# A change to a kernel

A Trainium2 kernel in raw Bass. Each change is traced through the code before it is run; then its result is given, and at the end why.

## The inputs

The reference program's inputs, by name, type and shape:

~~~text
L0_attn_u: float32 [2, 2048, 512]
L0_attn_W_in: float32 [1160, 512]
L0_attn_conv_w: float32 [640, 1, 4]
L0_attn_conv_b: float32 [640]
L0_attn_W_out: float32 [512, 512]
L0_attn_A_log: float32 [8]
L0_attn_D_param: float32 [8]
L0_attn_dt_bias: float32 [8]
L0_ffn_W_up: float32 [2048, 512]
L0_ffn_W_gate: float32 [2048, 512]
L0_ffn_W_down: float32 [512, 2048]
~~~

## The kernel

This version passes the check below. Parts that the changes do not touch are left out, as marked.

~~~python
from contextlib import ExitStack
import concourse.bass as bass
from concourse import mybir
F32 = mybir.dt.float32
F16 = mybir.dt.float16
F8 = mybir.dt.float8e4
ALU = mybir.AluOpType
ACT = mybir.ActivationFunctionType
AX = mybir.AxisListType
P = 128
B, L, D, E = 2, 2048, 512, 2048
H, N, HD = 8, 64, 64
KD, KE = D // P, E // P
TG = 512
CH = TG // P
NG = B * L // TG
GB = NG // B
NCONV = (D + 2 * N) // P
TAPS = 4
DTW = 32
W_IN = 2 * D + 2 * N + H
# ... lines 22 to 24 left out
HT, HE, HK = TG // 2, D // 2, KE // 2
AS = 2.0 ** 7
A_MIN = -200.0
def macaron_kernel(nc, u, w_up, w_gate, w_down, w_in, w_out, conv_w, conv_b, head_par, out):
    top = ExitStack()
    def sb(ctx, name, shape, dt=F32):
        return ctx.enter_context(nc.sbuf_tensor(name, shape, dt))
    def ps(ctx, name, shape, dt=F32):
# ... lines 33 to 35 left out
    def sems(ctx, name, n):
        return [sem(ctx, f"{name}{i}") for i in range(n)]
    with top:
        xa = sb(top, "xa", [P, 3, CH, D])
        spare = sb(top, "spare", [P, 20 * D])
# ... lines 41 to 46 left out
        wd = sb(top, "wd", [P, 7, HK, HE], F8)
        xn = sb(top, "xn", [P, CH, D])
# ... lines 49 to 51 left out
        ident = sb(top, "ident", [P, P])
# ... lines 53 to 60 left out
        for n in (KD * W_IN, KD * D, NCONV * TAPS, NCONV, 3 * H, D // 2, D // 2, N, P, P, P // 2, KD):
# ... lines 62 to 72 left out
        def after(n):
            return n + 1
        def start_counts(eng, counting, head_start=()):
            ahead = dict(head_start)
# ... lines 77 to 82 stand in the diff
            ctx = ExitStack()
            with ctx:
                h = sb(ctx, tag + "h", [P, 2, 4, HT])
                sums = [behind.rearrange("p (s t) -> p s t", s=4), spare[:, 7680:8704].rearrange("p (s t) -> p s t", s=4)]
# ... lines 87 to 92 left out
                up_ps = [ps(ctx, f"{tag}up_ps{i}", [P, TG]) for i in range(2)]
                gate_ps = [ps(ctx, f"{tag}gate_ps{i}", [P, TG]) for i in range(2)]
                down_ps = ps(ctx, tag + "down_ps", [P, 4 * HE])
# ... lines 96 to 98 left out
                A_ps, B_ps, C_ps, E_ps, G_ps = up_ps, gate_ps[0], gate_ps[1], tr_ps[0], tr_ps[1]
# ... lines 100 to 111 left out
                hid_done = sems(ctx, tag + "hid_done", 2)
                sum_step = sem(ctx, tag + "sum_step")
                hhi_done = sem(ctx, tag + "hhi_done")
                hla_done = sems(ctx, tag + "hla_done", 2)
                hlo_done = sems(ctx, tag + "hlo_done", 2)
                down_done = sem(ctx, tag + "down_done")
                res_done = sem(ctx, tag + "res_done")
                sp_free = sem(ctx, tag + "sp_free")
                pe_free = sem(ctx, tag + "pe_free")
                x_in = sem(ctx, tag + "x_in")
                x_out = rows_out if first else sem(ctx, tag + "x_out")
# ... lines 123 to 132 left out
                if first:
                    ones = sb(ctx, "ones", [P, P])
                    raw_u = spare[:, 0:16 * D]
                    flat_hi, flat_lo = (v[:, :, :, :].rearrange("p k s t -> p (k s t)") for v in (hhi, hlo))
                    raw_d = [flat_lo[:, 5 * 7 * HT:5 * 7 * HT + 4096].bitcast(F32), xn[:, :, :].rearrange("p c d -> p (c d)"),
                             spare[:, 16 * D:20 * D], xa[:, 2, :, :].rearrange("p c d -> p (c d)")]
# ... lines 139 to 145 stand in the diff
                    nhalf = sb(ctx, "nhalf", [P, 3])
                    rscale = sb(ctx, "rscale", [P, 1])
                    prod = sb(ctx, "prod", [P, 2])
                    warm = sb(ctx, "warm", [P, 1])
                    const_done = sem(ctx, "const_done")
                    xn_done = sem(ctx, "xn_done")
# ... lines 152 to 158 stand in the diff
                    up_done = sem(ctx, "up_done")
                    sum_done = sem(ctx, "sum_done")
                    sc_done = sem(ctx, "sc_done")
                    mask_done = sem(ctx, "mask_done")
                    t_done = sem(ctx, "t_done")
                done_before = ()
                if first:
# ... lines 166 to 172 stand in the diff
                def raw_q(w, q):
                    if w == 2:
                        return raw_d[q]
                    at = q if w == 0 else 3 - q
                    return (raw_u, raw_g)[w][:, at * 2048:(at + 1) * 2048]
                TERNARY = ([(0, 0, 0, P), (0, 2, 0, P), (0, 0, P, 256), (0, 2, P, 256), (0, 0, 256, 512)]
                           + [(1, 0, 0, P), (1, 2, 0, P), (1, 0, P, 256), (1, 2, P, 256)]
                           + [(0, 2, 256, 512), (1, 0, 256, 512), (1, 2, 256, 512)]
                           + [(w, q, n, n + 256) for n in (0, 256) for q in (1, 3) for w in (0, 1)]
# ... lines 182 to 188 stand in the diff
                def sign_at(n):
                    return SIGNED.index(n)
                def pieces_after(i):
                    n = T_EARLY + sum(T_AFTER[:i])
                    return range(n, n + T_AFTER[i])
                def piece(n):
                    w, q, e0, e1 = TERNARY[n]
                    src = raw_q(w, q).rearrange("p (k e) -> p k e", k=4)[:, :, e0:e1]
                    if w < 2:
                        dst = (wu, wg)[w][:, :, q * 512 + e0:q * 512 + e1]
                    elif (q // 2, e0) == (0, HE):
                        dst = b12[:, 4 * q:4 * q + 4, :]
                    else:
                        dst = wd[:, {(0, 0): 0, (1, 0): 1, (1, HE): 2}[q // 2, e0], 4 * (q % 2):4 * (q % 2) + 4, :]
# ... lines 203 to 206 left out
                    return w, m[:, 0:4 * (e1 - e0)].rearrange("p (k e) -> p k e", k=4), src, dst
                def first_tr(k):
                    return (*tr_ps, *gate_ps)[k]
                def scale_bank(w):
                    return gate_ps[1][:, 0:PARTIAL[1]] if w == 1 else down_ps[:, 0:PARTIAL[w]]
                def first_up(i):
                    return down_ps[:, D * (i - 2):D * (i - 1)] if i in (2, 3) else up_ps[i % 2][:, :]
# ... lines 214 to 219 left out
                PRODUCT = dict(P1=(0, 1, ((0, 0), (0, 1), (1, 0), (1, 1))), P2=(1, 0, ((0, 0),)), P3=(2, 6, ((0, 1),)),
                               P4=(3, 2, ((1, 0),)), P5=(4, 3, ((0, 1), (1, 1))), P6=(5, 4, ((0, 1), (1, 0), (1, 1))),
                               P7=(6, 5, ((1, 0), (1, 1))))
                ORDER = ("P2", "P1", "P3", "P5", "P7", "P6", "P4")
                T_ORDER = ("P5", "P7", "P6", "P4")
                STEPS = [sum(len(PRODUCT[name][2]) for name in ORDER[:j + 1]) for j in range(7)]
                def down_at(g, name):
                    return after(7 * g + 1 + ORDER.index(name))
                def down_tile(t):
                    return after(t + 1 if t < CH - 1 else 7)
                def res_at(g, k):
                    return after(STEPS[-1] * g + k)
                BANK = (0, 1, 2, 0, 1, 0, 1)
                def bank(name):
                    n = BANK[ORDER.index(name)]
                    return up_ps[0][:, :] if n == 2 else down_ps[:, D * n:D * (n + 1)]
# ... lines 236 to 239 left out
                def product_at(g, name, p):
                    if name in ("P1", "P5", "P2") and p:
                        name, p = name + "n", p - 1
                    if p == 0:
                        n = ("P1", "P1n", "P5", "P6", "P2", "P7", "P3", "P5n", "P4", "P2n").index(name)
                    elif p < HK - 1:
                        n = 3 + 7 * p + ("P6", "P1n", "P7", "P3", "P5n", "P4", "P2n").index(name)
                    else:
                        n = 3 + 7 * p + ("P6", "P7", "P3", "P4").index(name)
# ... lines 249 to 254 left out
                def pair_sums_start(eng, ops, g, p):
# ... lines 256 to 262 left out
                    elif p:
# ... lines 264 to 266 left out
                    ops.tensor_tensor(S1, A21, A22, ALU.add).then_inc(sum_step, 1)
# ... lines 268 to 278 left out
                with nc.Block() as block:
                    @block.sync
                    def _(sp):
                        def turn_sums(g):
                            sp.wait_ge(rh_done, after(6 * (g - NC) + 6))
                            sp.wait_ge(rl_done, after(2 * (g - NC) + 2))
                            if g > NC:
                                sp.wait_ge(p_done, product_at(g - 1, "P4", HK - 1))
                            sp.sem_inc(sp_free, 1)
# ... lines 288 to 314 stand in the diff
                            if first and g + 1 == NG - 1:
                                sp.wait_ge(st_turned, 32 * (NG - NC))
# ... lines 317 to 329 stand in the diff
                        if first:
                            nc.gpsimd.memset(ones[:, :], 1.0).then_inc(const_done, 1)
                            nc.gpsimd.memset(neg_half[:, :], -0.5).then_inc(const_done, 1)
                            pool.wait_ge(const_done, 1)
                            nc.gpsimd.affine_select(out=ident[:, :], in_=ones[:, :], compare_op=ALU.is_equal, fill=0.0,
# ... lines 335 to 341 left out
                        def low_parts(g, p, part, src_sums):
                            pool.wait_ge(hhi_done, after(2 * (HK * g + p) + part + 1))
                            n = at_first(p)
                            for a, b, src in (((0, n, h[:, p % 2, 0:n, :]),), ((n, 3, h[:, p % 2, n:3, :]), (3, 7, src_sums)))[part]:
                                if a < b:
                                    last = nc.gpsimd.tensor_tensor(hlo[:, p, a:b, :], src, hhi[:, p, a:b, :], ALU.subtract)
                            last.then_inc((hla_done, hlo_done)[part][p % 2], 1)
                        def t_sums(a, b):
                            B11, B21, B22, T4, T1, T2, T3 = (wd[:, i, :, :] for i in range(7))
                            for n in range(a, b):
# ... lines 352 to 356 left out
                                at = slice(n % 4 * 2, n % 4 * 2 + 2)
                                nc.gpsimd.tensor_tensor(dst[:, at, :], x[:, at, :], y[:, at, :], ALU.subtract, saturate=False)\
                                  .then_inc(t_done, 1)
                        def s_sum(i):
                            which, n = i % 8 // 2, i // 8 + i % 2 * 2
                            at = slice(n * E // 4, (n + 1) * E // 4)
                            S1, S2, S3, S4 = (ws[:, k, :, at] for k in range(4))
                            A11, A12, A21, A22 = wu[:, 0:2, at], wu[:, 2:4, at], wg[:, 0:2, at], wg[:, 2:4, at]
# ... lines 365 to 368 left out
                            dst, a, b, op = ((S1, A21, A22, ALU.add), (S2, S1, A11, ALU.subtract),
# ... lines 370 to 403 left out
                        if first:
# ... lines 405 to 409 left out
                        with pool.Fori(NC + first, NG - 2) as g:
                            seven(g, g + 2)
                        seven(NG - 2, None)
                        seven(NG - 1, NG if first else None)
                    @block.scalar
# ... lines 415 to 427 stand in the diff
                              .then_inc(xhi_done, 1)
                        def sign(n):
                            w, m, src, dst = piece(n)
                            j = sign_at(n)
# ... lines 432 to 434 left out
                            elif j == 1:
# ... lines 436 to 439 left out
                            nc.scalar.activation(m, src, ACT.Sign, bias=half[:, w:w + 1]).then_inc(sign_done, 1)
# ... lines 441 to 443 left out
                        def rows_high(g, c):
# ... lines 445 to 447 left out
                            if first and g < NC + 2 and c == 0:
                                act.wait_ge(tern_done, N_TERN)
                            to = rows[g % 2][0][:, c, :, :]
                            for dst, src, step in ((to[:, 2:4, :], two(tr_ps[1][:, :]), 5), (to[:, 0:2, :], two(tr_ps[0][:, :]), 6),
                                                   (to[:, 4:7, :], tst[:, 1:4, :], 6)):
                                act.wait_ge(ln_step, after(6 * n + step))
                                nc.scalar.activation(dst, src, ACT.Copy, scale=XS).then_inc(rh_done, 1)
                        def silu(g, i):
                            acc = up_ps[i % 2][:, :]
                            if first:
# ... lines 458 to 463 left out
                            nc.scalar.activation(halves(i, i // 2 % 2), two(acc), ACT.Silu,
                                                 scale=silu_scale[:, 0:1]).then_inc(sil_done, 1)
                        if first:
                            act.wait_ge(const_done, 1)
# ... lines 468 to 485 stand in the diff
                        def hid_high(g, p):
                            for half in range(2):
                                act.wait_ge(hid_done[half], after(HK * g + p + 1))
# ... lines 489 to 495 left out
                        def direct_group():
# ... lines 497 to 502 left out
                            for i in range(KE):
# ... lines 504 to 509 left out
                                if i in (4, 6, 8):
                                    abs_sum(2, {4: 0, 6: 2, 8: 3}[i])
# ... lines 512 to 543 left out
                        def copy_u2(g, p):
                            act.wait_ge(p_done, product_at(g, "P6", p))
# ... lines 546 to 552 left out
                        def seven(g):
# ... lines 554 to 570 left out
                            if g + 2 < NG:
                                for c in range(2):
                                    rows_high(g + 2, c)
                            if first and g == NG - 1:
# ... lines 575 to 583 left out
                    def _(dve):
# ... lines 585 to 587 left out
                        def stats(g, c):
                            if c == 0:
                                dve.wait_ge(x_in, 16 * (g + 1) if first else 16 * max(g, 2))
                            nc.vector.bn_stats(stat[:, c, :], xa[:, slot(g), c, :]).then_inc(stat_done, 1)
# ... lines 592 to 641 left out
                        def hidden(g, i):
# ... lines 643 to 645 left out
                            at = halves(i, i // 2 % 2)
                            nc.vector.scalar_tensor_tensor(at, at, hid_scale[:, 0:1], two(gate_ps[i % 2][:, :]),
                                                           ALU.mult, ALU.mult).then_inc(hid_done[i % 2], 1)
                        def add_product(g, name):
                            j = ORDER.index(name)
                            dve.wait_ge(down_done, down_at(g, name))
                            for n, (row, column) in enumerate(PRODUCT[name][2]):
                                if n == 0 and j:
                                    dve.wait_ge(res_done, res_at(g, STEPS[j - 1]))
                                dst = xa[:, slot(g), 2 * row:2 * row + 2, HE * column:HE * (column + 1)]
                                src = bank(name).rearrange("p (m d) -> p m d", m=2)
                                nc.vector.scalar_tensor_tensor(dst, src, out_scale[:, 0:1], dst, ALU.mult, ALU.add)\
                                  .then_inc(res_done, 1)
# ... lines 659 to 706 left out
                        def add_tile(t):
                            done = (0, 1, 2, STEPS[2], STEPS[-1])
                            dve.wait_ge(down_done, down_tile(t))
                            if t:
                                dve.wait_ge(res_done, after(done[t]))
                            dst = xa[:, 0, t, :]
                            nc.vector.scalar_tensor_tensor(dst, down_ps[:, D * (t % 2):D * (t % 2 + 1)], out_scale[:, 0:1],
                                                           dst, ALU.mult, ALU.add).then_inc(res_done, done[t + 1] - done[t])
# ... lines 715 to 736 left out
                        def up_sum(g, p):
# ... lines 738 to 740 left out
                            nc.vector.tensor_tensor(B_ps[:, :], B_ps[:, :], p5_sb, ALU.add).then_inc(u4_done, 1)
                        def gate_sum(g, p):
                            dve.wait_ge(p_done, product_at(g, "P7", p))
                            nc.vector.tensor_tensor(G_ps[:, :], C_ps[:, :], p5_sb, ALU.add).then_inc(c22_done, 1)
                        def hidden_second(g, p):
                            dve.wait_ge(sil_done, after(KE * g + 2 * p + 2))
                            dve.wait_ge(c22_done, after(pair_of(g, p) + 1))
                            at = h[:, p % 2, 2:4, :]
                            nc.vector.scalar_tensor_tensor(at, at, hid_scale[:, 0:1], two(G_ps[:, :]), ALU.mult, ALU.mult)\
                              .then_inc(hid_done[1], 1)
                        def hidden_first(g, p):
                            dve.wait_ge(p_done, product_at(g, "P4", p))
                            dve.wait_ge(sil_done, after(KE * g + 2 * p + 1))
                            at = h[:, p % 2, 0:2, :]
                            nc.vector.scalar_tensor_tensor(at, at, hid_scale[:, 0:1], two(C_ps[:, :]), ALU.mult, ALU.mult)\
                              .then_inc(hid_done[0], 1)
                        def seven(g):
                            ln = g + 2 if g + 2 < NG else NG if first and g == NG - 1 else None
# ... lines 759 to 772 left out
                        if first:
                            dve.wait_ge(x_in, 16)
# ... lines 775 to 778 left out
                            normalize(0, xn)
                        steps = [0]
                        def step(ins):
                            steps[0] += 1
# ... lines 783 to 792 stand in the diff
                                                    apply_absolute_value=True).then_inc(abs_half_done, 1)
                        def weight_scale(w):
                            dve.wait_ge(sum_done, w + 1)
                            step(nc.vector.tensor_reduce(total[:, w:w + 1], scale_bank(w), AX.X, ALU.add))
                            for dst, by in ((half, 0.5), (nhalf, -0.5)):
# ... lines 798 to 800 left out
                                nc.vector.tensor_scalar(dst[:, w:w + 1], total[:, w:w + 1], by / (D * E), by * Q_EPS,
                                                        ALU.mult, ALU.add).then_inc(sc_done, 1)
                            dve.wait_ge(sc_done, steps[0])
                        def whole_scale(w):
                            step(nc.vector.tensor_scalar(scale[:, w:w + 1], total[:, w:w + 1], 1.0 / (D * E), Q_EPS,
                                                         ALU.mult, ALU.add))
                        def mask(n):
                            w, m, src, dst = piece(n)
                            nc.vector.tensor_scalar(m, src, nhalf[:, w:w + 1], None, ALU.is_lt).then_inc(mask_done, 1)
                        def combine(n):
                            w, m, src, dst = piece(n)
                            if w == 2 and TERNARY[n][1:3] == (0, HE):
                                dve.wait_ge(tern_done, n)
                            if n in OWN:
                                dve.wait_ge(mask_done, OWN.index(n) + 1)
                            else:
                                dve.wait_ge(sign_done, sign_at(n) + 1)
                            nc.vector.scalar_tensor_tensor(dst, src, half[:, w:w + 1], m, ALU.is_gt,
# ... lines 819 to 830 left out
                        if first:
# ... lines 832 to 858 left out
                        for g in range(NC, NG):
                            seven(g)
                    @block.tensor
                    def _(pe):
                        start_counts(pe, [ug_done, down_done, p_done]
                                     + ([tr_done] if first else []), done_before)
                        def transposes(n, k):
                            if k == 0:
                                pe.wait_ge(xn_done, after(n + 1))
                                if n:
                                    pe.wait_ge(c5_done, after(pair_of(NG, 0)))
                                    pe.wait_ge(hid_done[1], after(HK * NG))
                            if n:
                                pe.wait_ge(xlo_done[k % 2], after(2 * n + k // 2))
                            to = tr_ps[k % 2] if n else first_tr(k)
                            for c in range(CH):
                                last = nc.tensor.transpose(to[:, c * P:(c + 1) * P],
                                                           xn[:, c, k * P:(k + 1) * P], ident[:, :])
# ... lines 877 to 882 left out
                        def up_or_gate(i, which, k0=0, k1=KD, acc=None):
# ... lines 884 to 886 left out
                            if first:
                                pe.wait_ge(tern_done, 1 + max(n for n, (v, q, e0, e1) in enumerate(TERNARY)
# ... lines 889 to 895 left out
                        def product(g, name, m, p0=0, p1=HK):
                            weight, kind, _ = PRODUCT[name]
                            j = ORDER.index(name)
                            if m == 0 and p0 == 0:
                                if BANK[j] == 2:
                                    pe.wait_ge(sil_done, after(KE * (g + 1) - 1))
                                else:
                                    before = [k for k in range(j) if BANK[k] == BANK[j]]
                                    pe.wait_ge(res_done, res_at(g, STEPS[before[-1]] if before else 0))
# ... lines 905 to 911 left out
                            if first and m == 0 and p0 == 0:
                                pe.wait_ge(tern_done, N_TERN)
                                if name in T_ORDER:
                                    pe.wait_ge(t_done, 4 + 4 * T_ORDER.index(name))
                            at = bank(name)[:, m * HE:(m + 1) * HE]
# ... lines 917 to 936 left out
                        def down_tile_of(t, p0, p1):
                            if p0 == 0 and t > 1:
                                pe.wait_ge(res_done, after(t - 1))
# ... lines 940 to 944 left out
                            for p in range(p0, p1):
                                for upper in range(2):
                                    kind = 2 * (t // 2) + 1 - upper
                                    for part in (hhi, hlo):
                                        for j in range(2):
                                            w = (b12 if j else wd[:, 0, :, :], wd[:, 2 if j else 1, :, :])[upper]
                                            at = D * (t % 2) + HE * j
# ... lines 952 to 975 left out
                        SEVEN = dict(P1=(wu[:, 0:2, :], 0), P2=(wu[:, 2:4, :], 1), P3=(ws[:, 3, :, :], 4), P4=(wg[:, 2:4, :], 6),
                                     P5=(ws[:, 0, :, :], 2), P6=(ws[:, 1, :, :], 5), P7=(ws[:, 2, :, :], 3))
                        def of_pair(p, name, acc, fresh):
                            w, o = SEVEN[name]
                            pe.sem_inc(pe_free, 1)
                            for j, e in enumerate((p + HK, p)):
# ... lines 982 to 988 left out
                        def p1(g, p):
                            n = pair_of(g, p)
                            if p == 0:
                                pe.wait_ge(st_turned, 32 * (g - NC + 1))
                                pe.wait_ge(res_done, res_at(g - 1, STEPS[ORDER.index("P3")]))
# ... lines 994 to 1003 left out
                        def p6(g, p):
                            pe.wait_ge(u1_done, after(pair_of(g, p) + 1))
                            of_pair(p, "P6", B_ps, False).then_inc(p_done, 1)
# ... lines 1007 to 1015 left out
                        def seven(g):
                            FILL = 5
                            if first:
# ... lines 1019 to 1022 left out
                            for p in range(HK):
# ... lines 1024 to 1026 left out
                                elif p < HK - 1:
# ... lines 1028 to 1030 left out
                                if first and p == HK // 2:
# ... lines 1032 to 1039 left out
                                if p < HK - 1:
                                    p2(g, p + 1)
                            down(g, FILL)
                        if first:
# ... lines 1044 to 1060 stand in the diff
                            last.then_inc(up_done, 1)
                            up_or_gate(1, 0).then_inc(up_done, 1)
                            up_or_gate(2, 0, acc=first_up(2)).then_inc(up_done, 1)
                            up_or_gate(3, 0, 0, KD // 2, first_up(3))
# ... lines 1065 to 1075 left out
                        with pe.Fori(NC, NG) as g:
                            seven(g)
                        if first:
                            for k in range(KD):
                                transposes(1, k)
        def ssm_part():
            ctx = ExitStack()
            with ctx:
# ... lines 1084 to 1101 left out
                dtx = sb(ctx, "s_dtx", [P, D])
                dtxe = sb(ctx, "s_dtxe", [P, D])
# ... lines 1104 to 1118 left out
                turn = ps(ctx, "s_turn", [P, D])
                mix = ps(ctx, "s_mix", [P, 2 * D])
                bc = mix[:, 0:2 * P]
                y_ps = mix[:, D // 2:D // 2 + D].rearrange("p (k i) -> p k i", k=KD)
                st_ps = mix[:, 3 * D // 2:2 * D]
                out_ps = ps(ctx, "s_out", [P, D])
                x_in = sem(ctx, "s_x_in")
# ... lines 1126 to 1131 left out
                wide_free = sems(ctx, "s_wide_free", 2)
# ... lines 1133 to 1145 left out
                abs_done = sem(ctx, "s_abs_done")
# ... lines 1147 to 1168 left out
                res_done = sem(ctx, "s_res_done")
# ... lines 1170 to 1178 left out
                W_TR, W_BC, W_DTA, W_ALL = (0, 1, 2, 3), 4, 5, 16
                CONV = (4, 0, 1, 2, 3)
                FIRST, LAST, BEHIND = (0, 0), (GB - 1, 1), (GB, 0)
# ... lines 1182 to 1201 left out
                def cols(c):
# ... lines 1203 to 1222 left out
                with nc.Block() as block:
                    @block.sync
                    def _(sp):
                        def move_c(f):
                            n = order(f)
                            sp.wait_ge(xc_done, after(NCONV * n + 1))
                            for dst in (cz[half(0), f[1], :], cc[half(0), f[1], :], cc[half(1), f[1], :]):
                                sp.dma_start(dst, xc[N:2 * N, f[1], 4, :]).then_inc(cc_in, 16)
                        def load(f):
                            sp.wait_ge(xn_done, after(order(f)))
                            sp.dma_start(xa[:, 2, :, :], out_v[:, bass.ds(tile(f, 0), CH), :]).then_inc(x_in, 16)
                        def load_chunk(f, c):
                            sp.dma_start(xa[:, 0, c, :], out_v[:, bass.ds(tile(f, c), 1), :]).then_inc(r_in, 16)
                        def store_chunk(g, c):
                            q = CH * order(g) + c
                            sp.wait_ge(res_done, after(q + 1))
                            sp.dma_start(out_v[:, bass.ds(tile(g, c), 1), :], xa[:, 0, c, :]).then_inc(chunks_out, 16)
# ... lines 1240 to 1243 left out
                        sp.wait_ge(rows_out, 16 * NG)
                        sp.wait_ge(set_done, N_SET)
                        move_c(FIRST)
                        def group(g, front, ahead):
# ... lines 1248 to 1251 left out
                            for c in range(CH):
                                store_chunk(g, c)
                                if front is not None:
                                    sp.wait_ge(chunks_out, 16 * (CH * order(g) + c + 1))
                                    load_chunk(front, c)
                        all_groups(sp, group)
                        sp.wait_ge(cc_in, 48 * NG)
                    @block.gpsimd
                    def _(pool):
# ... lines 1261 to 1326 left out
                    def _(act):
                        start_counts(act, [*wide_free, pad_done, xc_done, exp_done, lx_done, ecb_done], done_before)
                        def copy_transposed(f, k):
                            bank, _ = wide_use(f, W_TR[k])
# ... lines 1331 to 1338 left out
                        def conv_start(f, i):
                            b, blk, n = f[1], CONV[i], NCONV * order(f) + i
                            bank, _ = wide_use(f, w_conv(f, i))
# ... lines 1342 to 1354 left out
                        def gate(f, i):
                            bank, _ = wide_use(f, w_z(f, i))
# ... lines 1357 to 1362 left out
                        def copy_dta(f, g):
                            bank, _ = wide_use(f, W_DTA)
# ... lines 1365 to 1368 left out
                        def softplus_exp(f):
                            act.wait_ge(abs_done, after(order(f) + 1))
                            nc.scalar.activation(sp_t[:, 1, :], sp_t[:, 0, :], ACT.Exp).then_inc(exp_done, 1)
                        def decays(f):
                            bank, _ = wide_use(f, w_dec(f))
# ... lines 1374 to 1434 left out
                    def _(dve):
# ... lines 1436 to 1438 left out
                        def stats(f):
                            dve.wait_ge(x_in, 16 * order(f))
                            for c in range(CH):
                                nc.vector.bn_stats(stat[:, c, :], xa[:, 2, c, :]).then_inc(stat_done, 1)
                        def variance(f):
# ... lines 1444 to 1447 left out
                            nc.vector.tensor_scalar(var[:, :], mv[:, :, 1], LN_EPS, None, ALU.add).then_inc(var_done, 1)
# ... lines 1449 to 1455 left out
                        def low_parts(k0, k1):
                            for k in range(k0, k1):
                                bank, _ = wide_use(BEHIND, k)
# ... lines 1459 to 1461 left out
                        def taps(f, i):
# ... lines 1463 to 1465 left out
                            for t in range(TAPS - 1):
                                if t:
                                    dve.wait_ge(tap_done, after((TAPS - 1) * n + t))
                                nc.vector.scalar_tensor_tensor(xc[:, b, blk, :], xpad[:, t:t + TG], cvw[:, blk, t:t + 1],
                                                               xc[:, b, blk, :], ALU.mult, ALU.add).then_inc(tap_done, 1)
                        def softplus_start(f):
                            bank, _ = wide_use(f, w_dt(f))
                            dve.wait_ge(dt_in, after(order(f) + 1))
                            nc.vector.tensor_reduce(dtv[:, :].rearrange("p (c h) -> p c h", h=H),
                                                    wide[bank][:, :].rearrange("p (c s n) -> p c n s", c=CH, n=DTW)[:, :, 0:H, :],
                                                    AX.X, ALU.add).then_inc(wide_free[bank], 1)
                            taken(dve, f, w_dt(f))
                            at = dtv[:, :].rearrange("p (c h) -> p c h", h=H)
# ... lines 1479 to 1481 left out
                            nc.vector.scalar_tensor_tensor(sp_t[:, 0, :], dtv[:, :], -1.0, dtv[:, :], ALU.mult, ALU.min)\
                              .then_inc(abs_done, 1)
# ... lines 1484 to 1515 left out
                        def residual(g, c):
# ... lines 1517 to 1519 left out
                            nc.vector.tensor_tensor(xa[:, 0, c, :], xa[:, 0, c, :], out_ps[:, :], ALU.add)\
                              .then_inc(res_done, 1)
                        def group(g, front, ahead):
                            b = g[1]
                            for c in range(CH):
# ... lines 1525 to 1553 left out
                                nc.vector.tensor_tensor(yv[:, :, :], y_ps, dx[:, :, :], ALU.add).then_inc(y1_done, 1)
# ... lines 1555 to 1575 left out
                                if not final(g, c):
                                    dve.wait_ge(st_done, after(q + 1))
                                    dve.wait_ge(s1_done, after(q + 1))
                                    nc.vector.tensor_tensor(state[b], state[b], st_ps, ALU.add).then_inc(s2_done, 1)
# ... lines 1580 to 1608 left out
                    def _(pe):
# ... lines 1610 to 1693 left out
                        def chunk_start(g, c):
# ... lines 1695 to 1701 left out
                            nc.tensor.transpose(bc[:, P:2 * P], xc[:, b, 4, cols(c)], ident[:, :]).then_inc(bc_done, 1)
# ... lines 1703 to 1738 left out
                        def project_out(g, c):
                            q = CH * order(g) + c
                            pe.wait_ge(y4_done, after(q + 1))
                            pe.wait_ge(res_done, after(q))
# ... lines 1743 to 1838 left out
~~~

## The check

Each version is built for the chip and then run in the instruction-level simulator with its race detector on. The run must end, and the outputs must be finite and agree with the reference within bounds. A version can fail by a data race, a semaphore race, a deadlock, NaN or inf, wrong values, a read of memory that it has not written, or a refusal by the build. The simulator fills memory that was never written with NaN and refuses most reads of bytes that still belong to an earlier tile.

## Change 1, to the kernel above

~~~diff
--- before.py
+++ after.py
@@ -77,6 +77,7 @@
             for s in counting:
                 eng.sem_inc(s, 1 + ahead.get(s, 0))
         out_v = out.rearrange("(t p) d -> p t d", p=P)
+        out_p = out.rearrange("(g p c) d -> g p (c d)", p=P, c=CH)
         def by_tile(ap):
             return ap.rearrange("p (c t) -> p c t", c=CH)
         def ffn_part(tag, first):
@@ -139,7 +140,7 @@
                     masks = [flat_hi[:, 49 * HT:49 * HT + 1024], flat_lo[:, 51 * HT:51 * HT + 1024]]
                     b12 = wd[:, 3, :, :]
                     raw_g = late[:, :]
-                    wsum = sb(ctx, "wsum", [P, 3, 6])
+                    wsum = sb(ctx, "wsum", [P, 3, 8])
                     total = sb(ctx, "total", [P, 3])
                     scale = sb(ctx, "scale", [P, 3])
                     half = sb(ctx, "half", [P, 3])
@@ -152,7 +153,7 @@
                     tr_done = sem(ctx, "tr_done")
                     xhi_done = sem(ctx, "xhi_done")
                     xlo_done = sems(ctx, "xlo_done", 2)
-                    raw_in = sems(ctx, "raw_in", 12)
+                    raw_in = sems(ctx, "raw_in", 13)
                     abs_done = sem(ctx, "abs_done")
                     abs_half_done = sem(ctx, "abs_half_done")
                     sign_done = sem(ctx, "sign_done")
@@ -166,7 +167,7 @@
                     done_before += ((sum_step, 4 * HK),)
                 else:
                     done_before += ((stat_done, CH), (mv_done, 1), (var_done, 1), (rstd_done, 1))
-                u_v = u.rearrange("(t p) d -> p t d", p=P)
+                u_p = u.rearrange("(g p c) d -> g p (c d)", p=P, c=CH)
                 raws = [(w_up, 0), (w_gate, 1), (w_down, 2)]
                 def slot(g):
                     return (g if first else g + 2) % 3
@@ -182,7 +183,7 @@
                            + [(2, q, n, n + HE) for q in range(4) for n in (0, HE)])
                 N_TERN, T_EARLY, T_AFTER = len(TERNARY), 9, (1, 1, 1, 1, 1, 1, 1, 2, 1, 1, 2, 2, 2, 2, 0, 0)
                 OWN = range(5)
-                PARTIAL = (6, 5, 4)
+                PARTIAL = (8, 5, 4)
                 SILU_AT, HALF_AT = 5, (2, 9, 12)
                 AT_DOWN = [n for n, (w, *_) in enumerate(TERNARY) if w == 2]
                 SIGNED = [n for n in range(N_TERN) if n not in OWN]
@@ -288,27 +289,45 @@
                             for dst, src in zip(xst, rows[g % 2]):
                                 sp.dma_start_transpose(dst.rearrange("p (n t) -> p n t", t=P),
                                                        src.rearrange("p c o d -> p (c o d)")).then_inc(st_turned, 16)
-                        def load(g, src, at):
-                            sp.dma_start(xa[:, slot(g), :, :], src[:, CH * at:CH * at + CH, :]).then_inc(x_in, 16)
+                        def of_group(g):
+                            return xa[:, slot(g), :, :].rearrange("p c d -> p (c d)")
+                        def load(g, src):
+                            sp.dma_start(of_group(g), src[g]).then_inc(x_in, 16)
+                        def load_next(g):
+                            sp.dma_start(xa[:, slot(g), :, :], out_v[:, 0:CH, :]).then_inc(x_in, 16)
                         def store(g):
                             sp.wait_ge(res_done, res_at(g, STEPS[-1]))
-                            sp.dma_start(out_v[:, CH * g:CH * g + CH, :], xa[:, slot(g), :, :]).then_inc(x_out, 16)
+                            if first or g:
+                                sp.dma_start(out_p[g], of_group(g)).then_inc(x_out, 16)
+                            else:
+                                sp.dma_start(out_v[:, 0:CH, :], xa[:, slot(0), :, :]).then_inc(x_out, 16)
+                        def store_last(g):
+                            at = STEPS[ORDER.index("P6")]
+                            sp.wait_ge(res_done, res_at(g, at - 2))
+                            sp.dma_start(out_p[g][:, 0:2 * D], xa[:, slot(g), 0:2, :].rearrange("p c d -> p (c d)"))\
+                              .then_inc(x_out, 16)
+                            for column, n in ((1, at), (0, STEPS[-1])):
+                                sp.wait_ge(res_done, res_at(g, n))
+                                cols = slice(HE * column, HE * (column + 1))
+                                sp.dma_start(out_p[g].rearrange("p (c d) -> p c d", c=CH)[:, 2:4, cols], xa[:, slot(g), 2:4, cols])\
+                                  .then_inc(x_out, 16)
                         if first:
-                            load(0, u_v, 0)
+                            load(0, u_p)
                             for w in (0, 1, 2):
                                 for q in range(4):
                                     if (w, q) == (2, 1):
                                         sp.wait_ge(tr_done, after(KD))
-                                    sp.dma_start(raw_q(w, q), raws[w][0][:, q * 2048:(q + 1) * 2048])\
-                                      .then_inc(raw_in[4 * w + q], 16)
+                                    for a, b in ((0, 1024), (1024, 2048)) if (w, q) == (0, 3) else ((0, 2048),):
+                                        sp.dma_start(raw_q(w, q)[:, a:b], raws[w][0][:, q * 2048 + a:q * 2048 + b])\
+                                          .then_inc(raw_in[4 * w + q if a == 0 else 12], 16)
                             sp.wait_ge(x_in, 16)
-                            load(1, u_v, 1)
+                            load(1, u_p)
                             sp.wait_ge(tern_done, N_TERN)
-                            load(2, u_v, 2)
+                            load(2, u_p)
                         else:
-                            load(2, out_v, 2)
+                            load(2, out_p)
                             sp.wait_ge(chunks_out, 16 * CH * NG)
-                            load(1, out_v, 1)
+                            load(1, out_p)
                         for g in range(NG):
                             if NC <= g + 1 < NG:
                                 turn_sums(g + 1)
@@ -317,13 +336,18 @@
                                 sp.wait_ge(t_done, 16)
                                 for dst, src in late_loads:
                                     sp.dma_start(dst, src[:, :]).then_inc(late_in, 16)
-                            store(g)
+                            if first or g < NG - 1:
+                                store(g)
+                            else:
+                                store_last(g)
                             if g < NG - 1:
                                 sp.wait_ge(x_out, 16 * (g + 1))
-                            if g + 3 < NG + first:
-                                load(g + 3, *((u_v, g + 3) if first and g + 3 < NG else (out_v, (g + 3) % NG)))
+                            if g + 3 < NG:
+                                load(g + 3, u_p if first else out_p)
+                            elif first and g + 3 == NG:
+                                load_next(NG)
                         if not first:
-                            sp.wait_ge(x_out, 16 * NG)
+                            sp.wait_ge(x_out, 16 * (NG + 2))
                     @block.gpsimd
                     def _(pool):
                         start_counts(pool, [rstd_done, *hla_done, *hlo_done], done_before)
@@ -415,13 +439,14 @@
                     def _(act):
                         start_counts(act, [sil_done, hhi_done, u1_done, u2_done, c5_done, rh_done]
                                      + ([xhi_done] if first else []), done_before)
-                        def abs_sum(w, q, n=2048):
+                        def abs_sum(w, q, a=0, b=2048):
                             at = q * 2048 if w < 2 else 6 * 7 * HT
-                            act.wait_ge(raw_in[4 * w + q], 16)
+                            act.wait_ge(raw_in[12 if (w, q) == (0, 3) and a else 4 * w + q], 16)
                             if w:
-                                act.wait_ge(abs_done, 4 * (w - 1) + q + 1 if w < 2 else 4 * w + max(q - 1, 0))
-                            nc.scalar.activation(flat_hi[:, at:at + n], raw_q(w, q)[:, 0:n], ACT.Abs,
-                                                 accum_out=wsum[:, w, q:q + 1]).then_inc(abs_done, 1)
+                                act.wait_ge(abs_done, q + 1 + q // 3 if w < 2 else 9 + max(q - 1, 0))
+                            to = 4 if a else q
+                            nc.scalar.activation(flat_hi[:, at + a:at + b], raw_q(w, q)[:, a:b], ACT.Abs,
+                                                 accum_out=wsum[:, w, to:to + 1]).then_inc(abs_done, 1)
                         def high_part(k):
                             act.wait_ge(tr_done, after(k + 1))
                             nc.scalar.activation(xhi[:, k], by_tile(first_tr(k)[:, :]), ACT.Copy, scale=XS)\
@@ -468,18 +493,19 @@
                             nc.scalar.activation(warm[:, :], ones[:, 0:1], ACT.Silu)
                             abs_sum(0, 0)
                             abs_sum(0, 1)
-                            abs_sum(0, 2, 1024)
+                            abs_sum(0, 2, 0, 1024)
                             high_part(0)
                             high_part(1)
-                            abs_sum(0, 3, 1024)
+                            abs_sum(0, 3, 0, 512)
+                            abs_sum(0, 3, 1024, 1536)
                             high_part(2)
                             high_part(3)
                             for q in range(3):
                                 abs_sum(1, q)
-                            abs_sum(1, 3, 1024)
+                            abs_sum(1, 3, 0, 1024)
                         def hid_high_direct(p):
                             if p == 6:
-                                act.wait_ge(abs_done, 11)
+                                act.wait_ge(abs_done, 12)
                             for i in range(2):
                                 act.wait_ge(hid_done[i], after(p + 1))
                             nc.scalar.activation(hhi[:, p, 0:4, :], h[:, p % 2, :, :], ACT.Copy).then_inc(hhi_done, 2)
@@ -783,10 +809,11 @@
                             ins.then_inc(sc_done, 1)
                             dve.wait_ge(sc_done, steps[0])
                         def abs_half(w, q):
-                            dve.wait_ge(raw_in[4 * w + q], 16)
-                            at = 4 if (w, q) != (0, 3) else 5
-                            nc.vector.tensor_reduce(wsum[:, w, at:at + 1], raw_q(w, q)[:, 1024:2048], AX.X, ALU.add,
-                                                    apply_absolute_value=True).then_inc(abs_half_done, 1)
+                            for n, (at, a, b) in enumerate({(0, 2): ((5, 1024, 2048),), (0, 3): ((6, 512, 1024), (7, 1536, 2048)),
+                                                            (1, 3): ((4, 1024, 2048),)}[w, q]):
+                                dve.wait_ge(raw_in[12 if n else 4 * w + q], 16)
+                                nc.vector.tensor_reduce(wsum[:, w, at:at + 1], raw_q(w, q)[:, a:b], AX.X, ALU.add,
+                                                        apply_absolute_value=True).then_inc(abs_half_done, 1)
                         def abs_whole(w, q):
                             dve.wait_ge(raw_in[4 * w + q], 16)
                             nc.vector.tensor_reduce(wsum[:, w, q:q + 1], raw_q(w, q), AX.X, ALU.add,
@@ -1044,17 +1071,22 @@
                             pe.wait_ge(const_done, 3)
                         if first:
                             def weight_sum(w):
-                                pe.wait_ge(abs_done, (4, 8, 11)[w])
-                                pe.wait_ge(abs_half_done, 2 + w)
+                                pe.wait_ge(abs_done, (5, 9, 12)[w])
+                                pe.wait_ge(abs_half_done, 3 + w)
                                 nc.tensor.matmul(scale_bank(w), ones[:, :], wsum[:, w, 0:PARTIAL[w]],
                                                  start=True, stop=True).then_inc(sum_done, 1)
                             def last_sum(i):
                                 if i == 10:
                                     pe.wait_ge(tern_done, 1 + pieces_after(8)[-1])
                                     weight_sum(2)
+                            def keep_busy(n):
+                                for _ in range(n):
+                                    nc.tensor.matmul(up_ps[1][:, 0:P], ident[:, :], ones[:, :], start=True, stop=True)
                             for k in range(KD):
                                 transposes(0, k)
+                            keep_busy(5)
                             weight_sum(0)
+                            keep_busy(7)
                             for k in range(KD):
                                 pe.wait_ge(xlo_done[k % 2], after(k // 2 + 1))
                                 last = up_or_gate(0, 0, k, k + 1)
~~~

### Trace

1. The diff in order.
   - `out_p`: a DRAM view in which row g·512+p·4+c sits at partition p, slot c.
   - `wsum` grows from [P,3,6] to [P,3,8].
   - `raw_in` grows from 12 to 13 semaphores.
   - `u_v` becomes `u_p`; `PARTIAL[0]` goes from 6 to 8.
   - SP: `load`, `load_next`, `store` and `store_last`; `raw_q(0,3)` arrives by two DMAs; the final `x_out` wait changes.
   - ACT: `abs_sum` takes a range and its waits change; the (0,3) call becomes two; `hid_high_direct` waits for 12.
   - DVE: `abs_half` uses a table of ranges.
   - PE: `weight_sum` waits change; `keep_busy` writes `up_ps[1][:, 0:P]`.

2. Row layout, first part. `load(g, u_p)` puts row 512g+4p+c at (p, c), and `store` takes `out_p[g]` because `first or g` is true. The same row goes back to the same place. The FFN's result for a token depends on that token alone, so a permutation within a group is harmless. Is any group handed to the next part in the wrong layout? Slot NG is filled by `load_next(NG)` from `out_v[:, 0:CH]` into slot 8%3=2, which is the (t p) layout the ssm part uses in `load` and `load_chunk`. It runs at g=5, after `sp.wait_ge(x_out, 16 * (g + 1))` = 96, so `store(0)` has landed. Rows 0 to 511 are the same bytes in both views. The ssm part further waits for `rows_out` 16·8, and the first part issues exactly eight stores. This closes.

3. Row layout, last part. `slot(0)`=2, `slot(1)`=0, `slot(2)`=1. Group 0 is never loaded by this part; it is left in `xa[:, 2]` by the ssm `load`, which reads `out_v`. `store(0)` has `first` false and g=0, so it uses `out_v[:, 0:CH]`, the matching layout. `tile` is left out, but the old store also wrote slot 2 to those rows. Groups 2 and 1 load from `out_p`, rows 1024-1535 and 512-1023, the same row sets as before. The order against the ssm stores is therefore unchanged, and group 1 still follows `chunks_out`. Groups 3 to 7 load at g=0 to 4 after the x_out waits. `x_in` still receives one DMA per group, so `16 * max(g, 2)` keeps its meaning.

4. `store_last(7)`. Product sizes in `ORDER` are 1,4,1,2,2,3,1, so `STEPS` is 1,5,6,8,10,13,14. `at`=13, and the first wait is for 11 steps. Could row 0 still change after step 11? P6 is `((0,1),(1,0),(1,1))`, so step 11 is its (0,1), and P4 touches only (1,0). Quadrants (0,0) and (0,1) are final. Step 13 finishes (1,1), and column 1 of chunks 2:4 is then stored. Step 14 finishes (1,0), and column 0 follows. Each later DVE write is to bytes outside the DMA in flight. The DVE queue is strict FIFO by the Trainium skill's page on TensorE, and each step raises `res_done` itself, so value 11 identifies step 11.

5. The count at the end: stores 0 to 6 give seven, the last group gives three, ten in all, or 160 = 16·(NG+2). The wait takes the full sum, and at g=6 the value 112 was already waited for, so no partial count passes. This agrees with the semaphore rule on the Trainium skill's DMA page. The three DMA shapes are [128,1024] and twice [128,2,256] on both sides; the quadrants cover chunks 0:4 and columns 0:512 once each.

6. Split raw load. For (0,3), a=0 raises `raw_in[3]` and a=1024 raises `raw_in[12]`. Does a reader touch the upper half after only `raw_in[3]`? `abs_sum(0,3,0,512)` waits for index 3; `abs_sum(0,3,1024,1536)` picks index 12. `abs_half(0,3)` reads 512:1024 after index 3 and 1536:2048 after index 12. The later masks and combines run on DVE, which has waited for both by then, and signs run on ACT, which has too. Both DMAs precede the `tr_done` wait of (2,1), so no cycle arises.

7. Partial sums. For w=0, ACT writes columns 0,1,2,3 and 4 (`to = 4 if a else q`), DVE writes 5 (0,2), 6 and 7 (0,3). All eight are written before the matmul reads `wsum[:, 0, 0:8]`. The ranges of (0,3), namely 0:512, 512:1024, 1024:1536 and 1536:2048, cover it once. For (0,2), ACT takes 0:1024 and DVE 1024:2048. For w=1, columns 0-3 come from ACT and 4 from DVE. For w=2, four columns as before.

8. `abs_done`: w=0 now gives 5, w=1 ends at 9, and (2,0), (2,2), (2,3) end at 12. `weight_sum` waits 5, 9, 12. The scratch waits for w=1 are `q + 1 + q // 3` = 1,2,3,5: each q overwrites `flat_hi` at q·2048 after the same q of w=0. For w=2 they are 9, 10, 11, of which 10 and 11 cover the previous use of the shared scratch. `hid_high_direct` at p=6 waits 12, where 11 was the old total.

9. `abs_half_done`: 1 for (0,2), 2 for (0,3), 1 for (1,3), then one more for w=2. `3 + w` gives 3, 4, 5, where the old totals were 2, 3, 4. The DVE call sites, and any further wait on these counts (lines 432-439, for example), are left out; nothing printed conflicts.

10. `keep_busy`. Does it spoil a live bank? It writes `up_ps[1]`, while `first_tr` uses `tr_ps` and `gate_ps`, `scale_bank(0)` is in `down_ps`, and `up_or_gate(0, ...)` uses `up_ps[0]`. The first user of `up_ps[1]` is `up_or_gate(1, 0)`, later on the same PE queue; matmuls complete in program order by the Trainium skill's TensorE page. Its readers are released by later counts. `ident` and `ones` are covered by `pe.wait_ge(const_done, 3)`. The operands are fp32 128×128 into one bank, legal.

11. Space: `wsum` adds 24 bytes per partition and one semaphore is added; the totals cannot be formed from the printed lines, and the growth is small.

12. Weighing: no fault follows from the printed lines. The riskiest new access is the early store of rows 0:2 in the last group, closed by `PRODUCT`, where steps 12 to 14 touch only row 1. The second is group 0's layout, closed by the `out_v` branch of `store`. The remaining doubt lies in left-out waits on `abs_done`. The forecast is that it passes.

Verdict before the run: it passes the check (chance of passing: 85 in 100).

### Result

The version passed the check. It also gave the right result on a Trainium2 chip.

## Why change 1 passed

A near version failed with a semaphore race:

~~~text
SemaphoreRace: Activation (I-479) waits for semaphore $143 raw_in3 >= 16, which can be met by SP (I-56) (incremented it to 16) and also by SP (I-57) (incremented it to 32): on hardware the wait may pass after either.
~~~

From that version to this one:

~~~diff
--- before.py
+++ after.py
@@ -154,5 +154,5 @@
                     xhi_done = sem(ctx, "xhi_done")
                     xlo_done = sems(ctx, "xlo_done", 2)
-                    raw_in = sems(ctx, "raw_in", 12)
+                    raw_in = sems(ctx, "raw_in", 13)
                     abs_done = sem(ctx, "abs_done")
                     abs_half_done = sem(ctx, "abs_half_done")
@@ -320,5 +320,5 @@
                                     for a, b in ((0, 1024), (1024, 2048)) if (w, q) == (0, 3) else ((0, 2048),):
                                         sp.dma_start(raw_q(w, q)[:, a:b], raws[w][0][:, q * 2048 + a:q * 2048 + b])\
-                                          .then_inc(raw_in[4 * w + q], 16)
+                                          .then_inc(raw_in[4 * w + q if a == 0 else 12], 16)
                             sp.wait_ge(x_in, 16)
                             load(1, u_p)
@@ -442,5 +442,5 @@
                         def abs_sum(w, q, a=0, b=2048):
                             at = q * 2048 if w < 2 else 6 * 7 * HT
-                            act.wait_ge(raw_in[4 * w + q], 16 * (2 if (w, q) == (0, 3) and a else 1))
+                            act.wait_ge(raw_in[12 if (w, q) == (0, 3) and a else 4 * w + q], 16)
                             if w:
                                 act.wait_ge(abs_done, q + 1 + q // 3 if w < 2 else 9 + max(q - 1, 0))
@@ -812,5 +812,5 @@
                             for n, (at, a, b) in enumerate({(0, 2): ((5, 1024, 2048),), (0, 3): ((6, 512, 1024), (7, 1536, 2048)),
                                                             (1, 3): ((4, 1024, 2048),)}[w, q]):
-                                dve.wait_ge(raw_in[4 * w + q], 16 * (n + 1))
+                                dve.wait_ge(raw_in[12 if n else 4 * w + q], 16)
                                 nc.vector.tensor_reduce(wsum[:, w, at:at + 1], raw_q(w, q)[:, a:b], AX.X, ALU.add,
                                                         apply_absolute_value=True).then_inc(abs_half_done, 1)
~~~

The near version broke at the load of `raw_q(0, 3)`, which the change splits into two DMAs. Both are issued from SP with no wait between them. In the near version both raised `raw_in[4 * w + q]`, that is `raw_in[3]`. The message names that pair: a wait for `raw_in3 >= 16` can be met by I-56, which brought it to 16, or by I-57, which brought it to 32.

The rule is in the message and in the Trainium skill's DMA page: a wait for one DMA must not count on a semaphore that another DMA in flight also raises. Sharing is safe where the wait takes the full sum, as the last `x_out` wait does for the three DMAs of `store_last`, or where each increment that the wait does not count is ordered after the wait or after the increments that it counts. Sixteen engines finish independently, so increments of the second DMA can fill the count of the first, and 16 does not show that columns 0:1024 have landed.

In this version `raw_in[4 * w + q if a == 0 else 12]` gives the upper half index 12, and `sems(ctx, "raw_in", 13)` makes it. The readers follow. `abs_sum` takes 12 only for (0, 3) with a nonzero `a`, so 0:512 waits on index 3 and 1024:1536 on index 12. `abs_half` waits on index 3 for 512:1024 and on `raw_in[12 if n else 4 * w + q]` for 1536:2048. Each `raw_in` semaphore now has one DMA and reaches 16 only when that DMA is complete.

The trace in hindsight. The forecast was right. Step 6 decided it: it paired each half's DMA with its own index and each printed reader with the right one. It checked coverage rather than saying why a shared index would fail. Recounted: `STEPS` 1, 5, 6, 8, 10, 13, 14; `abs_done` 5, 9, 12; `x_out` 160. Step 2 rested on the left-out FFN code giving each token a result that depends on that token alone, step 3 on the left-out `tile`, step 9 on left-out DVE calls and waits; the pass settles these for the simulator, and the right chip result agrees with it.

To carry over. When one DMA is split into two issued without a wait between them, check that each piece has its own semaphore and that every reader waits on the one for the columns it reads, or else that every reader waits for the full sum of both or is already ordered, by other waits, after the pieces it reads.
